# A change to a kernel

A Trainium2 kernel in Tile. Each change is traced through the code before it is run; then its result is given, and at the end why.

## The inputs

The reference program's inputs, by name, type and shape:

~~~text
x: float32 [4, 512, 512]
ctx_512: float32 [4, 512, 128]
L0_xattn_q_norm_w: float32 [512]
L0_xattn_k_norm_w: float32 [128]
L0_xattn_w_out: float32 [512, 512]
L0_ffn_W_router: float32 [512, 8]
L0_ffn_W_gate: float32 [512, 1376]
L0_ffn_W_up: float32 [512, 1376]
L0_ffn_W_down: float32 [1376, 512]
L0_ffn_sA_gate: float32 [512, 8]
L0_ffn_sB_gate: float32 [8, 1376]
L0_ffn_sA_up: float32 [512, 8]
L0_ffn_sB_up: float32 [8, 1376]
L0_ffn_sA_down: float32 [1376, 8]
L0_ffn_sB_down: float32 [8, 512]
L0_ffn_A_gate: float32 [8, 512, 8]
L0_ffn_B_gate: float32 [8, 8, 1376]
L0_ffn_A_up: float32 [8, 512, 8]
L0_ffn_B_up: float32 [8, 8, 1376]
L0_ffn_A_down: float32 [8, 1376, 8]
L0_ffn_B_down: float32 [8, 8, 512]
L0_ffn_expert_bias: float32 [8]
L1_xattn_W_k: float32 [128, 128]
L1_xattn_b_k: float32 [128]
L1_xattn_ln_gamma: float32 [512]
L1_xattn_ln_beta: float32 [512]
L1_ffn_router_w: float32 [64, 512]
L1_ffn_w_gate: float32 [64, 512, 192]
L1_ffn_w_up: float32 [64, 512, 192]
L1_ffn_w_down: float32 [64, 192, 512]
~~~

## The kernel

This version passes the check below. Parts that the changes do not touch are left out, as marked.

~~~python
import math
from contextlib import ExitStack
import concourse.bass as bass
import concourse.tile as tile
from concourse import mybir
from concourse.masks import make_causal_mask, make_identity
from concourse._compat import with_exitstack
F32 = mybir.dt.float32
F32R = mybir.dt.float32r
BF16 = mybir.dt.bfloat16
F16 = mybir.dt.float16
I32 = mybir.dt.int32
AF = mybir.ActivationFunctionType
ALU = mybir.AluOpType
AX = mybir.AxisListType
P = 128
B, T, C = 4, 512, 512
CK = 128
NT = B * T // P
TB = T // P
NC = C // P
NG, NN, HD = 4, 4, 32
NE0, RANK, DFF = 8, 8, 1376
RE = RANK * NE0 + RANK
FCH = [(f, min(P, DFF - f)) for f in range(0, DFF, P)]
NE, TOPK, F, CAP = 64, 8, 192, 128
ROWS = B * T + CAP
TINY = 2.0**-126
XE = C + NE
GROUPS = [(0, 1, 2), (3, 4, 5), (6, 7, 8), (9, 10)]
WA = 104
AHEAD = 10
RZ = P - RE
@with_exitstack
def kernel_body(ctx: ExitStack, tc: tile.TileContext, a: dict, out: bass.AP):
    nc = tc.nc
    pool = lambda name, bufs, **kw: tc.tile_pool(name=name, bufs=bufs, **kw)
    PSUM = bass.MemoryType.PSUM
    cst = ctx.enter_context(pool("cst", 1))
    sm = ctx.enter_context(pool("sm", 4))
    dram = ctx.enter_context(pool("dram", 1, space=bass.MemoryType.DRAM))
    ident = cst.tile([P, P], F32, name="ident")
    make_identity(nc, ident)
    nhalf = cst.tile([P, 8], F32, name="nhalf")
    nc.gpsimd.memset(nhalf, -0.5)
    def rpow(dst, src, eps):
        n = src.shape[1]
        e = sm.tile([P, 8], F32, tag="rpow", name="rpow")
        nc.vector.tensor_scalar(e[:, :n], src, eps, None, ALU.add)
        nc.gpsimd.tensor_tensor(dst, e[:, :n], nhalf[:, :n], ALU.pow)
    def moments(src, n=1):
        mv = sm.tile([P, n, 2], F32, tag=f"mv{n}", name="mv")
        for i, s in enumerate(src):
            st = sm.tile([P, 6], F32, tag="st", name="st")
            nc.vector.bn_stats(st, s)
            nc.vector.bn_aggr(mv[:, i, :], st)
        return mv
    def split(hi, lo, src):
        nc.scalar.copy(hi, src)
        nc.vector.tensor_tensor(lo, src, hi.bitcast(F32), ALU.subtract)
    def products(to, left, right, start, stop):
        pairs = ((0, 0), (0, 1), (1, 0))
        for k, (m, n) in enumerate(pairs):
            nc.tensor.matmul(to, left[m], right[n], start=start and k == 0, stop=stop and k == 2)
    xd = [dram.tile([P, TB, C], F32, name=f"xd{b}") for b in range(B)]
    wp = ctx.enter_context(pool("wp", 1))
    su_ctx = ExitStack()
    su = su_ctx.enter_context(pool("su", 1))
    araw = su.tile([P, NC, WA + RE], F32, tag="araw", name="araw")
    nc.gpsimd.memset(araw[:, :, RE:WA], 0.0)
    nc.scalar.dma_start(araw[:, :, :RE], a["a_gate"].rearrange("(c p) r -> p c r", p=P))
    nc.scalar.dma_start(araw[:, :, 96:WA], a["L0_ffn_W_router"].rearrange("(c p) e -> p c e", p=P))
    nc.scalar.dma_start(araw[:, :, WA:], a["a_up"].rearrange("(c p) r -> p c r", p=P))
    A = wp.tile([P, 2, NC, WA + RE], F32R, name="A")
    split(A[:, 0], A[:, 1], araw)
    bs = dram.tile([2, 2, P, DFF], F32R, name="bs").bitcast(F32)
    for k, name in enumerate(("b_gate", "b_up")):
        braw = su.tile([RE, DFF], F32, tag="braw", name="braw")
        nc.scalar.dma_start(braw, a[name])
        bh = su.tile([RE, 2, DFF], F32R, tag="bh", name="bh")
        split(bh[:, 0], bh[:, 1], braw)
        bf = bh.bitcast(F32)
        nc.scalar.dma_start(bs[k, 0, :RE], bf[:, 0])
        nc.scalar.dma_start(bs[k, 0, RE:], bf[:RZ, 0])
        nc.scalar.dma_start(bs[k, 1, :RE], bf[:, 1])
        nc.scalar.dma_start(bs[k, 1, RE : 2 * RE - RZ], bf[RZ:, 0])
    bdr = su.tile([RE, C], F32, tag="bdr", name="bdr")
    nc.scalar.dma_start(bdr, a["b_down"])
    bd = wp.tile([RE, 2, C], F32R, name="bd")
    split(bd[:, 0], bd[:, 1], bdr)
    su_ctx.close()
    at = ExitStack()
    ap = at.enter_context(pool("ap", 1))
    pa = at.enter_context(pool("pa", 2, space=PSUM))
    PA_BUFS = {"s": 2, "st": 2, "av": 1, "den": 1, "tr": 2}
    def bank(tag):
        return pa.tile([P, 512], F32, tag=tag, name=f"ps_{tag}", bufs=PA_BUFS[tag])
    mask = ap.tile([P, 512], F32, name="mask")
    nc.gpsimd.memset(mask[:, : 512 - P], 0.0)
    make_causal_mask(nc, mask[:, 512 - P :], mask_val=-1e30)
    identb = ap.tile([P, P], BF16, name="identb")
    nc.vector.tensor_copy(identb, ident)
    maskT = ap.tile([P, P], BF16, name="maskT")
    nc.gpsimd.memset(maskT, 0.0)
# ... lines 105 to 107 left out
    sel = ap.tile([P, NG, HD], F32, name="sel")
    nc.gpsimd.memset(sel, 0.0)
    for g in range(NG):
        nc.gpsimd.memset(sel[:, g, g : g + 1], 1.0)
    rope = ap.tile([P, 2, TB, HD // 2], F32, name="rope")
    nc.sync.dma_start(rope, a["rope"].rearrange("s (i p) d -> p s i d", p=P))
    cos = ap.tile([P, TB, HD], F32, name="cos")
    sin = ap.tile([P, TB, HD], F32, name="sin")
    for s in range(2):
        half = slice(s * HD // 2, (s + 1) * HD // 2)
        nc.vector.tensor_copy(cos[:, :, half], rope[:, 0])
        nc.vector.tensor_scalar(sin[:, :, half], rope[:, 1], 2.0 * s - 1.0, None, ALU.mult)
    qw = ap.tile([P, C], F32, name="qw")
    nc.gpsimd.dma_start(qw, a["L0_xattn_q_norm_w"].partition_broadcast(P))
    nc.vector.tensor_scalar(qw, qw, 1.0 / math.sqrt(HD), None, ALU.mult)
    kw = ap.tile([P, CK], F32, name="kw")
    nc.gpsimd.dma_start(kw, a["L0_xattn_k_norm_w"].partition_broadcast(P))
    def roped(dst, src, cs, sn, dims):
        tmp = ap.tile([P, C], F32, tag="rtmp", name="rtmp")
        h2 = HD // 2
        s4 = src.rearrange("p (h s d) -> p h s d", s=2, d=h2)
        t4 = tmp.rearrange("p (h s d) -> p h s d", s=2, d=h2)
        for s in range(2):
            half = slice(s * h2, (s + 1) * h2)
            nc.gpsimd.tensor_tensor(dims(t4[:, :, s, :]), dims(s4[:, :, 1 - s, :]), sn(half), ALU.mult)
        view = lambda t: dims(t.rearrange("p (h d) -> p h d", d=HD))
        nc.vector.tensor_tensor(view(src), view(src), cs(slice(0, HD)), ALU.mult)
        nc.vector.tensor_tensor(dst, src, tmp, ALU.add)
    wo = None
    NH = NG * NN
    K4 = 3 * HD + 2
    state = {}
    def queries(b):
        rows = slice(b * T, (b + 1) * T)
        x = ap.tile([P, TB, C], F32, tag="x", name="x")
        nc.sync.dma_start(x, a["x"][rows, :].rearrange("(i p) c -> p i c", p=P))
        ct = ap.tile([P, TB, CK], F32, tag="ct", name="ct", bufs=3)
        nc.sync.dma_start(ct, a["ctx_512"][rows, :].rearrange("(i p) c -> p i c", p=P))
        sq = ap.tile([P, TB, CK], F32, tag="sq", name="sq")
        nc.vector.tensor_tensor(sq, ct, ct, ALU.mult)
        rk = sm.tile([P, TB], F32, tag="rk", name="rk")
        nc.vector.tensor_reduce(rk, sq, AX.X, ALU.add)
        nc.vector.tensor_scalar(rk, rk, 1.0 / CK, None, ALU.mult)
        rpow(rk, rk, 1e-5)
        kn = ap.tile([P, TB, CK], F32, tag="sq", name="kn")
        nc.gpsimd.tensor_tensor(kn, ct, rk.unsqueeze(2).to_broadcast([P, TB, CK]), ALU.mult)
        nc.gpsimd.tensor_tensor(kn, kn, kw.unsqueeze(1).to_broadcast([P, TB, CK]), ALU.mult)
        kr = ap.tile([P, TB * CK], F32, tag="kr", name="kr")
        per = lambda t: t.rearrange("p (i h) d -> p i h d", i=TB)
        roped(
            kr, kn.rearrange("p i c -> p (i c)"),
            lambda half: cos[:, :, half].unsqueeze(2).to_broadcast([P, TB, NG, half.stop - half.start]),
            lambda half: sin[:, :, half].unsqueeze(2).to_broadcast([P, TB, NG, half.stop - half.start]),
            per,
        )
        tr = bank("tr")
        for i in range(TB):
            nc.tensor.transpose(tr[:, i * P : (i + 1) * P], kr[:, i * P : (i + 1) * P], ident)
        kT = ap.tile([P, 2, T], F32R, tag="hl", name="kT", bufs=2)
        split(kT[:, 0], kT[:, 1], tr)
        k4 = ap.tile([K4, NG, T], F32R, tag="k4", name="k4", bufs=2)
        nc.gpsimd.memset(k4[3 * HD :].bitcast(F32), 1.0)
        kf, k4f = kT.bitcast(F32), k4.bitcast(F32)
        for g in range(NG):
            gs = slice(g * HD, (g + 1) * HD)
            for r, s in enumerate((0, 0, 1)):
                nc.sync.dma_start(k4f[r * HD : (r + 1) * HD, g, :], kf[gs, s, :])
        mv = moments([x[:, i, :] for i in range(TB)], TB)
        rstd = sm.tile([P, TB], F32, tag="rstd4", name="rstd4")
        rpow(rstd, mv[:, :, 1], 1e-5)
        fac = sm.tile([P, TB], F32, tag="fac", name="fac")
        nc.vector.tensor_tensor(fac, rstd, rstd, ALU.mult)
        nc.vector.tensor_tensor(fac, fac, mv[:, :, 1], ALU.mult)
        rpow(fac, fac, 1e-5)
        nc.vector.tensor_tensor(fac, fac, rstd, ALU.mult)
        nb = sm.tile([P, TB], F32, tag="nb4", name="nb4")
        nc.vector.scalar_tensor_tensor(nb, mv[:, :, 0], -1.0, fac, ALU.mult, ALU.mult)
        qr = ap.tile([P, TB, C], F32, tag="qr", name="qr")
        for i in range(TB):
            xq = ap.tile([P, C], F32, tag="xq", name="xq", bufs=2)
            nc.scalar.activation(xq, x[:, i, :], AF.Identity, bias=nb[:, i : i + 1], scale=fac[:, i : i + 1])
            nc.gpsimd.tensor_tensor(xq, xq, qw, ALU.mult)
            roped(
                qr[:, i, :], xq,
                lambda half: cos[:, i, half].unsqueeze(1).to_broadcast([P, NH, half.stop - half.start]),
                lambda half: sin[:, i, half].unsqueeze(1).to_broadcast([P, NH, half.stop - half.start]),
                lambda t: t,
            )
        state[b] = {"ct": ct, "k4": k4, "qr": qr}
    def turned_queries(b, g):
        qr = state[b]["qr"]
        tr = bank("tr")
        for i in range(TB):
            nc.tensor.transpose(tr[:, i * P : (i + 1) * P], qr[:, i, g * P : (g + 1) * P], ident)
        qT = ap.tile([P, 2, T], F32R, tag="hl", name="qT", bufs=2)
        split(qT[:, 0], qT[:, 1], tr)
        q4 = ap.tile([K4, NN, T], F32R, tag="q4", name="q4", bufs=4)
        qf, q4f = qT.bitcast(F32), q4.bitcast(F32)
        for n in range(NN):
            ns = slice(n * HD, (n + 1) * HD)
            for r, s in enumerate((0, 1, 0)):
                nc.sync.dma_start(q4f[r * HD : (r + 1) * HD, n, :], qf[ns, s, :])
        state[b, g] = {"q4": q4, "m": sm.tile([P, TB, NN], F32, tag="m", name="m"), "pt": {}}
    def maxima(b, g, n):
        st, k4 = state[b, g], state[b]["k4"]
        for i in range(TB):
            w = (i + 1) * P
            s = bank("s")
            nc.tensor.matmul(
                s[:, :w], st["q4"][: 3 * HD, n, i * P : w], k4[: 3 * HD, g, :w], start=True, stop=True
            )
            junk = ap.tile([P, 512], F32, tag="junk", name="junk")
            nc.vector.tensor_tensor_reduce(
                junk[:, :w], s[:, :w], mask[:, 512 - w :], 1.0, -3e38, ALU.add, ALU.max, st["m"][:, i, n : n + 1]
            )
    def below(b, g):
        st = state[b, g]
        hl = sm.tile([P, TB, 2, NN], F32R, tag="mhl", name="mhl")
        nc.vector.tensor_scalar(hl[:, :, 0, :], st["m"], -1.0, None, ALU.mult)
        nc.vector.scalar_tensor_tensor(
            hl[:, :, 1, :], st["m"], -1.0, hl[:, :, 0, :].bitcast(F32), ALU.mult, ALU.subtract
        )
        tr = bank("tr")
        hf = hl.bitcast(F32).rearrange("p i s n -> p i (s n)")
        for i in range(TB):
            nc.tensor.transpose(tr[: 2 * NN, i * P : (i + 1) * P], hf[:, i, :], ident)
        mT = ap.tile([2 * NN, T], F32R, tag="mT", name="mT", bufs=2)
        nc.scalar.copy(mT, tr[: 2 * NN, :])
        for s in range(2):
            nc.sync.dma_start(
                st["q4"].bitcast(F32)[3 * HD + s : 3 * HD + s + 1], mT.bitcast(F32)[s * NN : (s + 1) * NN, :]
            )
    koff = [0, 512, 1024, 896]
    def exponentials(b, g, n):
        st, k4 = state[b, g], state[b]["k4"]
        pt = ap.tile([P, 1280], F32, tag="pt", name="pt", bufs=8)
        for lo, hi, kcs in ((0, 512, (0,)), (512, 1024, (1, 3)), (1024, 1280, (2,))):
            s = bank("st")
            for kc in kcs:
                o, w = koff[kc] - lo, T - kc * P
                nc.tensor.matmul(
                    s[:, o : o + w], k4[:, g, kc * P : (kc + 1) * P], st["q4"][:, n, kc * P :], start=True, stop=False
                )
                nc.tensor.matmul(s[:, o : o + P], identb, maskT, start=False, stop=True)
            nc.scalar.activation(pt[:, lo:hi], s[:, : hi - lo], AF.Exp)
        st["pt"][n] = pt
    def weighted(b, g, kc):
        st, sb = state[b, g], state[b]
        if kc == 0:
            st["av"] = bank("av")
            if g == 0:
                sb["den"] = bank("den")
        for to, by in ((st["av"], sb["ct"][:, kc, g * HD : (g + 1) * HD]), (sb["den"], sel[:, g, :])):
            den = to is sb["den"]
            for n in range(NN):
                nc.tensor.matmul(
                    to[n * HD : (n + 1) * HD, kc * P :], by,
                    st["pt"][n][:, koff[kc] : koff[kc] + T - kc * P],
                    start=kc == 0 and (g == 0 or not den), stop=kc == TB - 1 and (g == NG - 1 or not den),
                )
        if kc == TB - 1:
            st["avs"] = ap.tile([P, T], F32, tag="avs", name="avs", bufs=4)
            nc.scalar.copy(st["avs"], st["av"])
            del st["pt"], st["av"]
    def outputs(b):
        sb = state[b]
        den = ap.tile([P, T], F32, tag="dens", name="dens")
        nc.scalar.copy(den, sb["den"])
        tr = bank("tr")
        for i in range(TB):
            nc.tensor.transpose(tr[:, i * P : (i + 1) * P], den[:, i * P : (i + 1) * P], ident)
        inv = sm.tile([P, TB, NG, NN], F32, tag="inv", name="inv")
        for i in range(TB):
            nc.vector.reciprocal(
                inv[:, i], tr[:, i * P : (i + 1) * P].rearrange("p (n r) -> p r n", r=HD)[:, :NG, :]
            )
        aT = ap.tile([P, 2, NG, T], F32R, tag="aT", name="aT")
        for g in range(NG):
            wide = ap.tile([P, TB, NN, HD], F32, tag="widei", name="widei")
            tr = bank("tr")
            for i in range(TB):
                nc.vector.tensor_copy(wide[:, i], inv[:, i, g, :].unsqueeze(2).to_broadcast([P, NN, HD]))
                nc.tensor.transpose(tr[:, i * P : (i + 1) * P], wide[:, i].rearrange("p n d -> p (n d)"), ident)
            avs = state[b, g]["avs"]
            nc.vector.tensor_tensor(avs, tr, avs, ALU.mult)
            split(aT[:, 0, g], aT[:, 1, g], avs)
        for i in range(TB):
            x = ap.tile([P, C], F32, tag="xr", name="xr", bufs=2)
            nc.sync.dma_start(x, a["x"][b * T + i * P : b * T + (i + 1) * P, :])
            po = bank("tr")
            for g in range(NG):
                products(
                    po, [aT[:, s, g, i * P : (i + 1) * P] for s in range(2)], [wo[:, s, g] for s in range(2)],
                    g == 0, g == NG - 1,
                )
            nc.vector.tensor_tensor(x, po, x, ALU.add)
            nc.sync.dma_start(xd[b][:, i, :], x)
    queries(0)
    wo = ap.tile([P, 2, NG, C], F32R, name="wo")
    for g in range(NG):
        wor = ap.tile([P, C], F32, tag="junk", name="wor")
        nc.sync.dma_start(wor, a["w_out"][g * P : (g + 1) * P, :])
        split(wo[:, 0, g], wo[:, 1, g], wor)
    steps = [(b, g) for b in range(B) for g in range(NG)]
    SA = 2
    turned_queries(*steps[0])
    for k in range(-SA, len(steps) + 1):
        m = k + SA
        if 0 <= m < len(steps) and steps[m][1] == 0 and steps[m][0] + 1 < B:
            queries(steps[m][0] + 1)
        if m + 1 < len(steps):
            turned_queries(*steps[m + 1])
        for n in range(NN):
            if 0 <= k - 1:
                weighted(*steps[k - 1], n)
            if 0 <= k < len(steps):
                exponentials(*steps[k], n)
            if m < len(steps):
                maxima(*steps[m], n)
        if m < len(steps):
            below(*steps[m])
        if 0 <= k - 1 and steps[k - 1][1] == NG - 1:
            outputs(steps[k - 1][0])
    at.close()
    l1 = ExitStack()
    xp = l1.enter_context(pool("xp", 2, side="right"))
    lp = l1.enter_context(pool("lp", 1, side="right"))
    ps = ctx.enter_context(pool("ps", 2, space=PSUM))
    ff = ExitStack()
    fp = ff.enter_context(pool("fp", 1))
    PS_BUFS = {"gu": 3, "zd": 1, "po": 2, "l1": 2}
    def bank(tag):
        return ps.tile([P, 512], F32, tag=tag, name=f"ps_{tag}", bufs=PS_BUFS[tag])
    def transposed(dst, src, tag):
        tr = bank(tag)
        for c in range(NC):
            nc.tensor.transpose(tr[:, c * P : (c + 1) * P], src[:, c * P : (c + 1) * P], ident)
        split(dst[:, 0], dst[:, 1], tr.rearrange("p (c t) -> p c t", t=P))
    eb = fp.tile([P, NE0], F32, name="eb")
    nc.gpsimd.dma_start(eb, a["L0_ffn_expert_bias"].partition_broadcast(P))
    lower = fp.tile([P, NE0, NE0], F32, name="lower")
    nc.gpsimd.memset(lower, 0.0)
    for e in range(1, NE0):
        nc.gpsimd.memset(lower[:, e, :e], 1.0)
    wscr = [dram.tile([P, 2, 2, NC, P], F32R, name=f"wscr{j}") for j in range(len(FCH))]
    dscr = [dram.tile([P, 2, C + RE], F32R, name=f"dscr{j}") for j in range(len(FCH))]
    raws = {}
    def raw_tile(j):
        raws[j] = lp.tile([P, TB * XE], F32, tag="xe", name="raw") if j % 2 else lp.tile([P, 2 * NC * T], F32, tag="lT", name="raw")
    def wide(b, j):
        f, n = FCH[j]
        w = fp.tile([P, 2, 2, NC, P], F32R, tag="w", name="w", bufs=2)
        bw = fp.tile([P, 2, 2, P], F32R, tag="bw", name="bw", bufs=2)
        if b == 0:
            raw = raws[j][:, : 2 * NC * P].rearrange("p (k c f) -> p k c f", k=2, c=NC)
            for k, name in enumerate(("L0_ffn_W_gate", "L0_ffn_W_up")):
                nc.sync.dma_start(
                    raw[:, k, :, :n], a[name][:, f : f + n].rearrange("(c p) f -> p c f", p=P)
                )
            for k in range(2):
                split(w[:, 0, k, :, :n], w[:, 1, k, :, :n], raw[:, k, :, :n])
            nc.sync.dma_start(wscr[j].bitcast(F32)[:, :, :, :, :n], w.bitcast(F32)[:, :, :, :, :n])
        else:
            nc.sync.dma_start(w.bitcast(F32)[:, :, :, :, :n], wscr[j].bitcast(F32)[:, :, :, :, :n])
        bwf = bw.bitcast(F32)
        nc.sync.dma_start(bwf[:, :, 0, :n], bs[:, 0, :, f : f + n].rearrange("k p f -> p k f"))
        k1 = 2 * RE - RZ
        nc.sync.dma_start(bwf[:k1, :, 1, :n], bs[:, 1, :k1, f : f + n].rearrange("k p f -> p k f"))
        return w, bw
    def down(b, j):
        f, n = FCH[j]
        d = fp.tile([P, 2, C + RE], F32R, tag="d", name="d", bufs=4)
        if b == 0:
            raw = raws[j][:, 2 * NC * P : 2 * NC * P + C + RE]
            nc.sync.dma_start(raw[:n, :C], a["L0_ffn_W_down"][f : f + n, :])
            nc.sync.dma_start(raw[:n, C:], a["a_down"][f : f + n, :])
            split(d[:n, 0], d[:n, 1], raw[:n])
            nc.sync.dma_start(dscr[j].bitcast(F32)[:n], d.bitcast(F32)[:n])
        else:
            nc.sync.dma_start(d.bitcast(F32)[:n], dscr[j].bitcast(F32)[:n])
        return d
    def normed(b):
        x = xp.tile([P, TB, C], F32, tag="x", name="x")
        nc.scalar.dma_start(x, xd[b])
        hT = fp.tile([P, 2, NC, T], F32R, tag="hT", name="hT")
        mv = moments([x[:, i, :] for i in range(TB)], TB)
        r = sm.tile([P, TB], F32, tag="rstd4", name="rstd4")
        rpow(r, mv[:, :, 1], 1e-5)
        for i in range(TB):
            h = lp.tile([P, C], F32, tag="h", name="h", bufs=2)
            nc.vector.tensor_scalar(h, x[:, i, :], mv[:, i, 0:1], r[:, i : i + 1], ALU.subtract, ALU.mult)
            transposed(hT[:, :, :, i * P : (i + 1) * P], h, "l1")
        return x, hT
    def ranks(lgT):
        lg = bank("zd")
        for i in range(TB):
            nc.tensor.transpose(
                lg[:, i * NE0 : (i + 1) * NE0], lgT[96:WA, i * P : (i + 1) * P], ident[96:WA, 96:WA]
            )
        shape = [P, TB * NE0, NE0]
        s = sm.tile([P, TB, NE0], F32, tag="s", name="s")
        nc.scalar.activation(s.rearrange("p i e -> p (i e)"), lg[:, : TB * NE0], AF.Sigmoid)
        bi = sm.tile([P, TB, NE0], F32, tag="bi", name="bi")
        nc.vector.tensor_tensor(bi, s, eb.unsqueeze(1).to_broadcast([P, TB, NE0]), ALU.add)
        gt = fp.tile(shape, F32, tag="gt", name="gt")
        eq = fp.tile(shape, F32, tag="eq", name="eq")
# ... lines 414 to 421 left out
        w = sm.tile([P, TB, NE0], F32, tag="w", name="w")
# ... lines 423 to 427 left out
        den = sm.tile([P, TB], F32, tag="den", name="den")
# ... lines 429 to 431 left out
        we = fp.tile([P, TB, RE], F32, tag="we", name="we")
        nc.gpsimd.memset(we[:, :, RE - RANK :], 1.0 / RANK)
        tr = bank("zd")
# ... lines 435 to 441 left out
        wT = fp.tile([RE, T], F32, tag="wT", name="wT")
        nc.scalar.copy(wT, tr[:RE, :])
        return wT
    def feed_forward(b, x, hT):
        zs = []
        for lo, hi in ((0, WA), (WA, WA + RE)):
# ... lines 448 to 454 left out
        lgT = fp.tile([WA, T], F32, tag="lgT", name="lgT")
        nc.scalar.copy(lgT[96:WA, :], zs[0][96:WA, :])
        wT = ranks(lgT)
        z0 = fp.tile([P, 2, T], F32R, tag="z0", name="z0")
        z1 = fp.tile([P, 2, T], F32R, tag="z1", name="z1")
        zl = fp.tile([RE, 2, T], F32R, tag="zl", name="zl")
        for k in range(2):
            zf = fp.tile([RE, T], F32, tag="zf", name="zf")
# ... lines 463 to 466 left out
        k1 = 2 * RE - RZ
# ... lines 468 to 470 left out
        for group in GROUPS:
            hids, ds = {}, {}
            for j in group:
# ... lines 474 to 489 left out
                sg = fp.tile([P, T], F32, tag="sg", name="sg", bufs=2)
                nc.scalar.activation(sg[:n, :], gu[0][:n, :], AF.Silu)
                nc.vector.tensor_tensor(sg[:n, :], gu[1][:n, :], sg[:n, :], ALU.mult)
                hid = fp.tile([P, 2, T], F32R, tag="hid", name="hid", bufs=4)
# ... lines 494 to 499 left out
            if last in group:
                zf = fp.tile([RE, T], F32, tag="zf", name="zf")
                nc.vector.tensor_tensor(zf, zd[:RE, :], wT, ALU.mult)
                zw = fp.tile([RE, 2, T], F32R, tag="zw", name="zw")
# ... lines 504 to 516 left out
    def loaded(shape, src, name):
        raw = lp.tile(shape, F32, name=name)
        nc.scalar.dma_start(raw, src)
        return raw
    def halves(raw, shape, name):
        t = lp.tile([shape[0], 2] + shape[1:], F32R, name=name)
        split(t[:, 0], t[:, 1], raw)
        return t
# ... lines 525 to 527 left out
    gam = lp.tile([P, T], F32, name="gam")
    nc.gpsimd.dma_start(gam, a["L1_xattn_ln_gamma"].partition_broadcast(P))
    bet = lp.tile([P, T], F32, name="bet")
    nc.gpsimd.dma_start(bet, a["L1_xattn_ln_beta"].partition_broadcast(P))
    def counted(shape, pattern, base, mult, name, dtype=F32):
        i = lp.tile(shape, I32, tag="cnt_i", name="cnt_i")
        nc.gpsimd.iota(i, pattern=pattern, base=base, channel_multiplier=mult)
        t = lp.tile(shape, dtype, name=name)
        nc.vector.tensor_copy(t, i)
        return t
# ... lines 538 to 542 left out
    ones = lp.tile([P, P], BF16, name="ones")
    nc.gpsimd.memset(ones, 1.0)
    upto = lp.tile([P, P], BF16, name="upto")
# ... lines 546 to 548 left out
    count = lp.tile([P, NE], BF16, name="count")
    nc.gpsimd.memset(count, 0.0)
    got = lp.tile([CAP, NE], F32, name="got")
    nc.gpsimd.memset(got, 0.0)
    table = dram.tile([ROWS, XE], F32, name="table")
    zero = lp.tile([P, TB, XE], F32, tag="xe", name="zero")
# ... lines 555 to 557 left out
    def layer1(b, x):
        rows = slice(b * T, (b + 1) * T)
        cb = lp.tile([P, TB, CK], F32, tag="cb", name="cb")
        nc.scalar.dma_start(cb, a["ctx_512"][rows, :].rearrange("(i p) c -> p i c", p=P))
        tr = bank("l1")
        for i in range(TB):
            nc.tensor.transpose(tr[:, i * P : (i + 1) * P], cb[:, i, :], ident)
        cT = lp.tile([CK, 2, T], F32R, tag="cT", name="cT")
# ... lines 566 to 568 left out
        kvf = lp.tile([CK, T], F32, tag="kvf", name="kvf")
        nc.scalar.activation(kvf, pk, AF.Identity, bias=bcol)
        kvT = lp.tile([CK, 2, T], F32R, tag="kvT", name="kvT")
        split(kvT[:, 0], kvT[:, 1], kvf)
        tr = bank("l1")
        for i in range(TB):
            nc.tensor.transpose(tr[:, i * P : (i + 1) * P], kvf[:, i * P : (i + 1) * P], ident)
        kv = lp.tile([P, 2, TB, CK], F32R, tag="kv", name="kv")
        split(kv[:, 0], kv[:, 1], tr.rearrange("p (i d) -> p i d", d=CK))
        hT = lp.tile([P, 2, NC, T], F32R, tag="lT", name="lT")
        mv = moments([x[:, i, :] for i in range(TB)], TB)
        r = sm.tile([P, TB], F32, tag="rstd4", name="rstd4")
        rpow(r, mv[:, :, 1], 1e-5)
        for i in range(TB):
            h = lp.tile([P, C], F32, tag="h", name="h", bufs=2)
            nc.vector.tensor_scalar(h, x[:, i, :], mv[:, i, 0:1], r[:, i : i + 1], ALU.subtract, ALU.mult)
            transposed(hT[:, :, :, i * P : (i + 1) * P], h, "l1")
        po = bank("l1")
        for c in range(NC):
            products(po, [kv[:, s, c] for s in range(2)], [hT[:, s, c] for s in range(2)], c == 0, c == NC - 1)
        of = lp.tile([CK, T], F32, tag="kvf", name="of")
        nc.scalar.mul(of, po, C ** -0.5)
        oT = lp.tile([CK, 2, T], F32R, tag="cT", name="oT")
        split(oT[:, 0], oT[:, 1], of)
        xe = lp.tile([P, TB, XE], F32, tag="xe", name="xe")
        mv2 = sm.tile([P, TB, 2], F32, tag="mv2", name="mv2")
        for i in range(TB):
# ... lines 596 to 600 left out
            rstd = sm.tile([P, 1], F32, tag="rstd", name="rstd")
            rpow(rstd, mv[:, 0, 1:2], 1e-6)
            nb = sm.tile([P, 1], F32, tag="nb", name="nb")
            nc.vector.tensor_scalar(nb, mv[:, 0, 0:1], rstd, -1.0, ALU.mult, ALU.mult)
            s = lp.tile([P, T], F32, tag="s", name="s", bufs=2)
            nc.scalar.activation(s, sim, AF.Identity, bias=nb, scale=rstd)
            nc.gpsimd.tensor_tensor(s, s, gam, ALU.mult)
            mx = sm.tile([P, 1], F32, tag="mx", name="mx")
            nc.vector.tensor_tensor_reduce(s, s, bet, 1.0, -3e38, ALU.add, ALU.max, mx)
            nmx = sm.tile([P, 1], F32, tag="nmx", name="nmx")
            nc.vector.tensor_scalar(nmx, mx, -1.0, None, ALU.mult)
            tot = sm.tile([P, 1], F32, tag="tot", name="tot")
# ... lines 613 to 615 left out
            st = sm.tile([P, 6], F32, tag="st", name="st")
# ... lines 617 to 619 left out
        hT = lp.tile([P, 2, NC, T], F32R, tag="lT", name="lT")
        r = sm.tile([P, TB], F32, tag="rstd4", name="rstd4")
# ... lines 622 to 631 left out
        lgT = lp.tile([NE, T], F32, tag="kvf", name="lgT")
        nc.scalar.copy(lgT, lg[:NE, :])
        tr = bank("l1")
        for i in range(TB):
            nc.tensor.transpose(tr[:, i * NE : (i + 1) * NE], lgT[:, i * P : (i + 1) * P], ident[:NE, :NE])
        tr = tr[:, : TB * NE].rearrange("p (i e) -> p i e", e=NE)
        wide4 = lambda t: t.unsqueeze(2).to_broadcast([P, TB, NE])
        mx = sm.tile([P, TB], F32, tag="mx4", name="mx4")
        nc.vector.tensor_reduce(mx, tr, AX.X, ALU.max)
        pe = lp.tile([P, TB, NE], F32, tag="pe", name="pe")
        nc.vector.tensor_tensor(pe, tr, wide4(mx), ALU.subtract)
        nc.scalar.activation(pe, pe, AF.Exp)
        tot = sm.tile([P, TB], F32, tag="tot4", name="tot4")
# ... lines 645 to 648 left out
        m8 = sm.tile([P, TB, TOPK], F32, tag="m8", name="m8")
        rest = lp.tile([P, TB, NE], F32, tag="rest", name="rest")
# ... lines 651 to 653 left out
        den = sm.tile([P, TB], F32, tag="den4", name="den4")
# ... lines 655 to 660 left out
        ch = lp.tile([P, TB, NE], BF16, tag="ch", name="ch")
# ... lines 662 to 670 left out
        key = lp.tile([P, TB, NE], F32, tag="key", name="key")
# ... lines 672 to 675 left out
        k8 = sm.tile([P, TB, TOPK], F32, tag="k8", name="k8")
        for i in range(TB):
            nc.vector.max(k8[:, i, :], key[:, i, :])
        e8 = sm.tile([P, TB, TOPK], F32, tag="e8", name="e8")
        nc.vector.tensor_scalar(e8, k8, 100.5, 1.0 / 256, ALU.subtract, ALU.mult)
        nc.vector.tensor_scalar(e8, e8, 1.5 * 2.0**23, 1.5 * 2.0**23, ALU.add, ALU.subtract)
        p8 = sm.tile([P, TB, TOPK], F32, tag="p8", name="p8")
        nc.vector.scalar_tensor_tensor(p8, e8, -256.0, k8, ALU.mult, ALU.add)
        put = bank("l1")
        for i in range(TB):
            at_slot = lp.tile([P, TOPK, CAP], F16, tag="at_slot", name="at_slot")
# ... lines 687 to 690 left out
            of_expert = lp.tile([P, TOPK, NE], F16, tag="of_expert", name="of_expert", bufs=2)
# ... lines 692 to 696 left out
            for k in range(TOPK):
                nc.tensor.matmul(
                    put[:, :NE], at_slot[:, k, :], of_expert[:, k, :],
                    start=(i == 0 and k == 0), stop=(i == TB - 1 and k == TOPK - 1),
                )
        nc.vector.tensor_tensor(got, put[:, :NE], got, ALU.add)
    FH = F // 2
    def weights(e):
        gu = mw.tile([P, 2, NC, F], F32, tag="gu", name="gu")
        d = mw.tile([FH, 2, C], F32, tag="d", name="d")
        nc.sync.dma_start(gu[:, 0], a["L1_ffn_w_gate"][e].rearrange("(p c) f -> p c f", c=NC))
        nc.sync.dma_start(gu[:, 1], a["L1_ffn_w_up"][e].rearrange("(p c) f -> p c f", c=NC))
        nc.sync.dma_start(d, a["L1_ffn_w_down"][e].rearrange("(c p) o -> p c o", c=2))
        return gu, d
    xh = normed(0)
    for b in range(B):
        feed_forward(b, *xh)
        x = xh[0]
        if b + 1 < B:
            xh = normed(b + 1)
        else:
            ff.close()
            mw = ctx.enter_context(pool("mw", AHEAD, reuse_waits="tile"))
            ws = [weights(e) for e in range(AHEAD)]
        layer1(b, x)
    fill = sm.tile([CAP, NE], F32, tag="fill", name="fill", bufs=1)
    nc.vector.tensor_scalar(fill, got, 0.5, empty, ALU.is_lt, ALU.mult)
    idx = cst.tile([CAP, NE], I32, name="idx")
    nc.vector.scalar_tensor_tensor(idx, got, -1.0, fill, ALU.add, ALU.add)
    l1.close()
    mo = ctx.enter_context(pool("mo", 2, side="right"))
    def gather(e):
        xg = mo.tile([CAP, XE], F32, tag="xg", name="xg", bufs=4)
        nc.gpsimd.indirect_dma_start(
            out=xg, out_offset=None, in_=table,
            in_offset=bass.IndirectOffsetOnAxis(ap=idx[:, e : e + 1], axis=0),
        )
        return xg
    def splits(gu, d):
        w = mo.tile([P, 2, 2, NC, F], F32R, tag="w", name="w")
        split(w[:, 0], w[:, 1], gu)
        wd = mo.tile([FH, 2, 2, C], F32R, tag="wd", name="wd", bufs=3)
        nc.gpsimd.tensor_scalar(wd[:, 0], d, 1.0, 1.0, ALU.mult, ALU.mult)
        nc.vector.tensor_tensor(wd[:, 1], d, wd[:, 0].bitcast(F32), ALU.subtract)
        return w, wd
    def turned(xg):
        tr = bank("l1")
        xv = xg[:, :C].rearrange("s (p c) -> s c p", c=NC)
        for c in range(NC):
            nc.tensor.transpose(tr[:, c * P : (c + 1) * P], xv[:, c, :], ident)
        xT = mo.tile([P, 2, NC, CAP], F32R, tag="xT", name="xT")
        split(xT[:, 0], xT[:, 1], tr.rearrange("p (c s) -> p c s", s=CAP))
        return xT
    def hidden(xT, w):
        m = bank("gu")[:, : 2 * F].rearrange("s (k f) -> s k f", f=F)
        for c in range(NC):
            products(m, [xT[:, s, c] for s in range(2)], [w[:, s, :, c, :] for s in range(2)], c == 0, c == NC - 1)
        h = mo.tile([CAP, F], F32, tag="hm", name="hm")
        nc.scalar.activation(h, m[:, 0], AF.Silu)
        nc.vector.tensor_tensor(h, m[:, 1], h, ALU.mult)
        return h
    def turned_hidden(h):
        tr = bank("zd")
        for c in range(2):
            nc.tensor.transpose(tr[:FH, c * P : (c + 1) * P], h[:, c * FH : (c + 1) * FH], ident)
        hT = mo.tile([FH, 2, 2, CAP], F32R, tag="hmT", name="hmT")
        split(hT[:, 0], hT[:, 1], tr[:FH, : 2 * CAP].rearrange("p (c s) -> p c s", s=CAP))
        return hT
    def result(e, xg, hT, wd):
        po = bank("po")
        for c in range(2):
            products(po, [hT[:, s, c] for s in range(2)], [wd[:, s, c] for s in range(2)], c == 0, c == 1)
        y = mo.tile([CAP, C], F32, tag="y", name="y")
        nc.scalar.mul(y, po, xg[:, C + e : C + e + 1])
        nc.gpsimd.indirect_dma_start(
            out=out, out_offset=bass.IndirectOffsetOnAxis(ap=idx[:, e : e + 1], axis=0),
            in_=y, in_offset=None, compute_op=ALU.add,
        )
# ... lines 775 to 790 left out
_INS = [
# ... lines 792 to 796 left out
def kernel(**inputs):
# ... lines 798 to 808 left out
    for n in ("gate", "up", "down"):
        A, Bm = v[f"L0_ffn_A_{n}"], v[f"L0_ffn_B_{n}"]
        A = A.transpose(1, 0, 2).reshape(A.shape[1], NE0 * RANK)
        v[f"a_{n}"] = np.concatenate([A, v[f"L0_ffn_sA_{n}"]], axis=1)
        v[f"b_{n}"] = np.concatenate([Bm.reshape(NE0 * RANK, -1), v[f"L0_ffn_sB_{n}"]], axis=0)
    inv = np.float32(1.0) / np.float32(10000.0) ** (np.arange(0, HD, 2, dtype=np.float32) / np.float32(HD))
# ... lines 815 to 818 left out
    for name in _INS:
        x = np.ascontiguousarray(v[name])
        arrays[f"in_{name}_dram"] = x
        args[name] = nc.dram_tensor(f"in_{name}_dram", x.shape, _mybir.dt.from_np(x.dtype), kind="ExternalInput").ap()
    o = nc.dram_tensor("out_0_dram", (ROWS, C), F32, kind="ExternalOutput").ap()
# ... lines 824 to 828 left out
~~~

## The check

Each version is built for the chip and then run in the instruction-level simulator with its race detector on. The run must end, and the outputs must be finite and agree with the reference within bounds. A version can fail by a data race, a semaphore race, a deadlock, NaN or inf, wrong values, a read of memory that it has not written, or a refusal by the build. The simulator fills memory that was never written with NaN and refuses most reads of bytes that still belong to an earlier tile. Tile gives a tile its slot at its first write; tiles of one tag take their slots in the order in which the code first writes them, while other ready work may be reordered; a deadlock over slots is found when the kernel is built.

## Change 1, to the kernel above

~~~diff
--- before.py
+++ after.py
@@ -64,38 +64,13 @@
             nc.tensor.matmul(to, left[m], right[n], start=start and k == 0, stop=stop and k == 2)
     xd = [dram.tile([P, TB, C], F32, name=f"xd{b}") for b in range(B)]
     wp = ctx.enter_context(pool("wp", 1))
-    su_ctx = ExitStack()
-    su = su_ctx.enter_context(pool("su", 1))
-    araw = su.tile([P, NC, WA + RE], F32, tag="araw", name="araw")
-    nc.gpsimd.memset(araw[:, :, RE:WA], 0.0)
-    nc.scalar.dma_start(araw[:, :, :RE], a["a_gate"].rearrange("(c p) r -> p c r", p=P))
-    nc.scalar.dma_start(araw[:, :, 96:WA], a["L0_ffn_W_router"].rearrange("(c p) e -> p c e", p=P))
-    nc.scalar.dma_start(araw[:, :, WA:], a["a_up"].rearrange("(c p) r -> p c r", p=P))
-    A = wp.tile([P, 2, NC, WA + RE], F32R, name="A")
-    split(A[:, 0], A[:, 1], araw)
-    bs = dram.tile([2, 2, P, DFF], F32R, name="bs").bitcast(F32)
-    for k, name in enumerate(("b_gate", "b_up")):
-        braw = su.tile([RE, DFF], F32, tag="braw", name="braw")
-        nc.scalar.dma_start(braw, a[name])
-        bh = su.tile([RE, 2, DFF], F32R, tag="bh", name="bh")
-        split(bh[:, 0], bh[:, 1], braw)
-        bf = bh.bitcast(F32)
-        nc.scalar.dma_start(bs[k, 0, :RE], bf[:, 0])
-        nc.scalar.dma_start(bs[k, 0, RE:], bf[:RZ, 0])
-        nc.scalar.dma_start(bs[k, 1, :RE], bf[:, 1])
-        nc.scalar.dma_start(bs[k, 1, RE : 2 * RE - RZ], bf[RZ:, 0])
-    bdr = su.tile([RE, C], F32, tag="bdr", name="bdr")
-    nc.scalar.dma_start(bdr, a["b_down"])
-    bd = wp.tile([RE, 2, C], F32R, name="bd")
-    split(bd[:, 0], bd[:, 1], bdr)
-    su_ctx.close()
     at = ExitStack()
-    ap = at.enter_context(pool("ap", 1))
+    ap = at.enter_context(pool("ap", 1, reuse_waits="tile"))
     pa = at.enter_context(pool("pa", 2, space=PSUM))
     PA_BUFS = {"s": 2, "st": 2, "av": 1, "den": 1, "tr": 2}
     def bank(tag):
         return pa.tile([P, 512], F32, tag=tag, name=f"ps_{tag}", bufs=PA_BUFS[tag])
-    mask = ap.tile([P, 512], F32, name="mask")
+    mask = ap.tile([P, 512], BF16, name="mask")
     nc.gpsimd.memset(mask[:, : 512 - P], 0.0)
     make_causal_mask(nc, mask[:, 512 - P :], mask_val=-1e30)
     identb = ap.tile([P, P], BF16, name="identb")
@@ -139,7 +114,7 @@
     state = {}
     def queries(b):
         rows = slice(b * T, (b + 1) * T)
-        x = ap.tile([P, TB, C], F32, tag="x", name="x")
+        x = ap.tile([P, TB, C], F32, tag="x", name="x", bufs=2)
         nc.sync.dma_start(x, a["x"][rows, :].rearrange("(i p) c -> p i c", p=P))
         ct = ap.tile([P, TB, CK], F32, tag="ct", name="ct", bufs=3)
         nc.sync.dma_start(ct, a["ctx_512"][rows, :].rearrange("(i p) c -> p i c", p=P))
@@ -182,18 +157,17 @@
         nc.vector.tensor_tensor(fac, fac, rstd, ALU.mult)
         nb = sm.tile([P, TB], F32, tag="nb4", name="nb4")
         nc.vector.scalar_tensor_tensor(nb, mv[:, :, 0], -1.0, fac, ALU.mult, ALU.mult)
-        qr = ap.tile([P, TB, C], F32, tag="qr", name="qr")
-        for i in range(TB):
-            xq = ap.tile([P, C], F32, tag="xq", name="xq", bufs=2)
-            nc.scalar.activation(xq, x[:, i, :], AF.Identity, bias=nb[:, i : i + 1], scale=fac[:, i : i + 1])
+        for i in range(TB):
+            xq = x[:, i, :]
+            nc.scalar.activation(xq, xq, AF.Identity, bias=nb[:, i : i + 1], scale=fac[:, i : i + 1])
             nc.gpsimd.tensor_tensor(xq, xq, qw, ALU.mult)
             roped(
-                qr[:, i, :], xq,
+                xq, xq,
                 lambda half: cos[:, i, half].unsqueeze(1).to_broadcast([P, NH, half.stop - half.start]),
                 lambda half: sin[:, i, half].unsqueeze(1).to_broadcast([P, NH, half.stop - half.start]),
                 lambda t: t,
             )
-        state[b] = {"ct": ct, "k4": k4, "qr": qr}
+        state[b] = {"ct": ct, "k4": k4, "qr": x}
     def turned_queries(b, g):
         qr = state[b]["qr"]
         tr = bank("tr")
@@ -207,7 +181,7 @@
             ns = slice(n * HD, (n + 1) * HD)
             for r, s in enumerate((0, 1, 0)):
                 nc.sync.dma_start(q4f[r * HD : (r + 1) * HD, n, :], qf[ns, s, :])
-        state[b, g] = {"q4": q4, "m": sm.tile([P, TB, NN], F32, tag="m", name="m"), "pt": {}}
+        state[b, g] = {"q4": q4, "m": sm.tile([P, TB, NN], F32, tag="m", name="m"), "pt": {}, "sum": {}}
     def maxima(b, g, n):
         st, k4 = state[b, g], state[b]["k4"]
         for i in range(TB):
@@ -216,7 +190,7 @@
             nc.tensor.matmul(
                 s[:, :w], st["q4"][: 3 * HD, n, i * P : w], k4[: 3 * HD, g, :w], start=True, stop=True
             )
-            junk = ap.tile([P, 512], F32, tag="junk", name="junk")
+            junk = ap.tile([P, 512], BF16, tag="junk", name="junk")
             nc.vector.tensor_tensor_reduce(
                 junk[:, :w], s[:, :w], mask[:, 512 - w :], 1.0, -3e38, ALU.add, ALU.max, st["m"][:, i, n : n + 1]
             )
@@ -251,90 +225,127 @@
                 nc.tensor.matmul(s[:, o : o + P], identb, maskT, start=False, stop=True)
             nc.scalar.activation(pt[:, lo:hi], s[:, : hi - lo], AF.Exp)
         st["pt"][n] = pt
+        sm_ = ap.tile([P, T - P], F32, tag="sum", name="sum", bufs=6)
+        nc.gpsimd.tensor_tensor(sm_, pt[:, P:T], pt[:, T : 2 * T - P], ALU.add)
+        for kc in (2, 3):
+            o = (kc - 1) * P
+            nc.gpsimd.tensor_tensor(sm_[:, o:], sm_[:, o:], pt[:, koff[kc] : koff[kc] + T - kc * P], ALU.add)
+        st["sum"][n] = sm_
     def weighted(b, g, kc):
         st, sb = state[b, g], state[b]
         if kc == 0:
             st["av"] = bank("av")
-            if g == 0:
-                sb["den"] = bank("den")
-        for to, by in ((st["av"], sb["ct"][:, kc, g * HD : (g + 1) * HD]), (sb["den"], sel[:, g, :])):
-            den = to is sb["den"]
-            for n in range(NN):
-                nc.tensor.matmul(
-                    to[n * HD : (n + 1) * HD, kc * P :], by,
-                    st["pt"][n][:, koff[kc] : koff[kc] + T - kc * P],
-                    start=kc == 0 and (g == 0 or not den), stop=kc == TB - 1 and (g == NG - 1 or not den),
-                )
+        for n in range(NN):
+            nc.tensor.matmul(
+                st["av"][n * HD : (n + 1) * HD, kc * P :], sb["ct"][:, kc, g * HD : (g + 1) * HD],
+                st["pt"][n][:, koff[kc] : koff[kc] + T - kc * P], start=kc == 0, stop=kc == TB - 1,
+            )
         if kc == TB - 1:
             st["avs"] = ap.tile([P, T], F32, tag="avs", name="avs", bufs=4)
             nc.scalar.copy(st["avs"], st["av"])
-            del st["pt"], st["av"]
-    def outputs(b):
+    def summed(b, g):
+        st, sb = state[b, g], state[b]
+        if g == 0:
+            sb["den"] = bank("den")
+        for lo, hi in ((0, P), (P, T)):
+            for n in range(NN):
+                by = st["pt"][n][:, :P] if lo == 0 else st["sum"][n]
+                nc.tensor.matmul(
+                    sb["den"][n * HD : (n + 1) * HD, lo:hi], sel[:, g, :], by,
+                    start=g == 0 and lo == 0, stop=g == NG - 1 and hi == T
+                )
+        del st["pt"], st["av"], st["sum"]
+    def inverses(b):
         sb = state[b]
-        den = ap.tile([P, T], F32, tag="dens", name="dens")
+        den = ap.tile([P, T], F32, tag="sq", name="dens")
         nc.scalar.copy(den, sb["den"])
         tr = bank("tr")
         for i in range(TB):
             nc.tensor.transpose(tr[:, i * P : (i + 1) * P], den[:, i * P : (i + 1) * P], ident)
-        inv = sm.tile([P, TB, NG, NN], F32, tag="inv", name="inv")
-        for i in range(TB):
-            nc.vector.reciprocal(
-                inv[:, i], tr[:, i * P : (i + 1) * P].rearrange("p (n r) -> p r n", r=HD)[:, :NG, :]
-            )
-        aT = ap.tile([P, 2, NG, T], F32R, tag="aT", name="aT")
+        sb["inv"] = sm.tile([P, TB, NG, NN], F32, tag="inv", name="inv")
+        nc.vector.reciprocal(
+            sb["inv"], tr.rearrange("p (i n r) -> p i r n", i=TB, r=HD)[:, :, :NG, :]
+        )
+        sb["aT"] = ap.tile([P, 2, NG, T], F32R, tag="aT", name="aT")
+    def scaled(b, g):
+        sb = state[b]
+        inv = ap.tile([P, TB, NN, HD], F32, tag="kr", name="inv")
+        nc.scalar.copy(inv, sb["inv"][:, :, g, :].unsqueeze(3).to_broadcast([P, TB, NN, HD]))
+        tr = bank("tr")
+        for i in range(TB):
+            nc.tensor.transpose(tr[:, i * P : (i + 1) * P], inv[:, i].rearrange("p n d -> p (n d)"), ident)
+        avs = state[b, g]["avs"]
+        nc.vector.tensor_tensor(avs, tr, avs, ALU.mult)
+        split(sb["aT"][:, 0, g], sb["aT"][:, 1, g], avs)
+    def output(b, i):
+        aT = state[b]["aT"]
+        x = ap.tile([P, C], F32, tag="xr", name="xr", bufs=2)
+        nc.sync.dma_start(x, a["x"][b * T + i * P : b * T + (i + 1) * P, :])
+        po = bank("tr")
         for g in range(NG):
-            wide = ap.tile([P, TB, NN, HD], F32, tag="widei", name="widei")
-            tr = bank("tr")
-            for i in range(TB):
-                nc.vector.tensor_copy(wide[:, i], inv[:, i, g, :].unsqueeze(2).to_broadcast([P, NN, HD]))
-                nc.tensor.transpose(tr[:, i * P : (i + 1) * P], wide[:, i].rearrange("p n d -> p (n d)"), ident)
-            avs = state[b, g]["avs"]
-            nc.vector.tensor_tensor(avs, tr, avs, ALU.mult)
-            split(aT[:, 0, g], aT[:, 1, g], avs)
-        for i in range(TB):
-            x = ap.tile([P, C], F32, tag="xr", name="xr", bufs=2)
-            nc.sync.dma_start(x, a["x"][b * T + i * P : b * T + (i + 1) * P, :])
-            po = bank("tr")
-            for g in range(NG):
-                products(
-                    po, [aT[:, s, g, i * P : (i + 1) * P] for s in range(2)], [wo[:, s, g] for s in range(2)],
-                    g == 0, g == NG - 1,
+            products(
+                po, [aT[:, s, g, i * P : (i + 1) * P] for s in range(2)], [wo[:, s, g] for s in range(2)],
+                g == 0, g == NG - 1,
+            )
+        nc.vector.tensor_tensor(x, po, x, ALU.add)
+        nc.sync.dma_start(xd[b][:, i, :], x)
+    A = wp.tile([P, 2, NC, WA + RE], F32R, name="A")
+    bd = wp.tile([RE, 2, C], F32R, name="bd")
+    def low_ranks():
+        for c in range(0, NC, 2):
+            raw = ap.tile([P, 2, WA + RE], F32, tag="kr", name="araw")
+            nc.gpsimd.memset(raw[:, :, RE:96], 0.0)
+            for lo, n, name in ((0, RE, "a_gate"), (96, NE0, "L0_ffn_W_router"), (WA, RE, "a_up")):
+                nc.sync.dma_start(
+                    raw[:, :, lo : lo + n], a[name][c * P : (c + 2) * P, :].rearrange("(c p) r -> p c r", p=P)
                 )
-            nc.vector.tensor_tensor(x, po, x, ALU.add)
-            nc.sync.dma_start(xd[b][:, i, :], x)
+            split(A[:, 0, c : c + 2], A[:, 1, c : c + 2], raw)
+        raw = ap.tile([RE, C], F32, tag="kr", name="bdr")
+        nc.sync.dma_start(raw, a["b_down"])
+        split(bd[:, 0], bd[:, 1], raw)
     queries(0)
     wo = ap.tile([P, 2, NG, C], F32R, name="wo")
     for g in range(NG):
-        wor = ap.tile([P, C], F32, tag="junk", name="wor")
+        wor = ap.tile([P, C], F32, tag="xr", name="wor", bufs=2)
         nc.sync.dma_start(wor, a["w_out"][g * P : (g + 1) * P, :])
         split(wo[:, 0, g], wo[:, 1, g], wor)
     steps = [(b, g) for b in range(B) for g in range(NG)]
     SA = 2
+    late = []
     turned_queries(*steps[0])
-    for k in range(-SA, len(steps) + 1):
+    for k in range(-SA, len(steps) + 3):
         m = k + SA
         if 0 <= m < len(steps) and steps[m][1] == 0 and steps[m][0] + 1 < B:
             queries(steps[m][0] + 1)
         if m + 1 < len(steps):
             turned_queries(*steps[m + 1])
+        if k == 0:
+            low_ranks()
         for n in range(NN):
-            if 0 <= k - 1:
-                weighted(*steps[k - 1], n)
+            if m < len(steps):
+                maxima(*steps[m], n)
             if 0 <= k < len(steps):
                 exponentials(*steps[k], n)
-            if m < len(steps):
-                maxima(*steps[m], n)
+            if 0 <= k - 1 < len(steps):
+                weighted(*steps[k - 1], n)
+            if late:
+                late.pop(0)()
         if m < len(steps):
             below(*steps[m])
-        if 0 <= k - 1 and steps[k - 1][1] == NG - 1:
-            outputs(steps[k - 1][0])
+        if 0 <= k - 1 < len(steps):
+            summed(*steps[k - 1])
+            b, g = steps[k - 1]
+            if g == NG - 1:
+                late = [lambda b=b: inverses(b)]
+                late += [lambda b=b, g=g: scaled(b, g) for g in range(NG)]
+                late += [lambda b=b, i=i: output(b, i) for i in range(TB)]
     at.close()
     l1 = ExitStack()
-    xp = l1.enter_context(pool("xp", 2, side="right"))
-    lp = l1.enter_context(pool("lp", 1, side="right"))
-    ps = ctx.enter_context(pool("ps", 2, space=PSUM))
+    xp = l1.enter_context(pool("xp", 2, side="right", reuse_waits="tile"))
+    lp = l1.enter_context(pool("lp", 1, side="right", reuse_waits="tile"))
+    ps = ctx.enter_context(pool("ps", 2, space=PSUM, reuse_waits="tile"))
     ff = ExitStack()
-    fp = ff.enter_context(pool("fp", 1))
+    fp = ff.enter_context(pool("fp", 1, reuse_waits="tile"))
     PS_BUFS = {"gu": 3, "zd": 1, "po": 2, "l1": 2}
     def bank(tag):
         return ps.tile([P, 512], F32, tag=tag, name=f"ps_{tag}", bufs=PS_BUFS[tag])
@@ -350,6 +361,7 @@
     for e in range(1, NE0):
         nc.gpsimd.memset(lower[:, e, :e], 1.0)
     wscr = [dram.tile([P, 2, 2, NC, P], F32R, name=f"wscr{j}") for j in range(len(FCH))]
+    bscr = [dram.tile([P, 2, 2, P], F32R, name=f"bscr{j}") for j in range(len(FCH))]
     dscr = [dram.tile([P, 2, C + RE], F32R, name=f"dscr{j}") for j in range(len(FCH))]
     raws = {}
     def raw_tile(j):
@@ -370,9 +382,19 @@
         else:
             nc.sync.dma_start(w.bitcast(F32)[:, :, :, :, :n], wscr[j].bitcast(F32)[:, :, :, :, :n])
         bwf = bw.bitcast(F32)
-        nc.sync.dma_start(bwf[:, :, 0, :n], bs[:, 0, :, f : f + n].rearrange("k p f -> p k f"))
         k1 = 2 * RE - RZ
-        nc.sync.dma_start(bwf[:k1, :, 1, :n], bs[:, 1, :k1, f : f + n].rearrange("k p f -> p k f"))
+        if b == 0:
+            raw = fp.tile([RE, 2, P], F32, tag="braw", name="braw", bufs=2)
+            for k, name in enumerate(("b_gate", "b_up")):
+                nc.sync.dma_start(raw[:, k, :n], a[name][:, f : f + n])
+            split(bw[:RE, :, 0, :n], bw[:RE, :, 1, :n], raw[:, :, :n])
+            nc.sync.dma_start(bwf[RE:, :, 0, :n], bwf[:RZ, :, 0, :n])
+            nc.sync.dma_start(bwf[RE:k1, :, 1, :n], bwf[RZ:RE, :, 0, :n])
+            nc.sync.dma_start(bscr[j].bitcast(F32)[:k1, :, :, :n], bwf[:k1, :, :, :n])
+            nc.sync.dma_start(bscr[j].bitcast(F32)[k1:, :, 0, :n], bwf[k1:, :, 0, :n])
+        else:
+            nc.sync.dma_start(bwf[:k1, :, :, :n], bscr[j].bitcast(F32)[:k1, :, :, :n])
+            nc.sync.dma_start(bwf[k1:, :, 0, :n], bscr[j].bitcast(F32)[k1:, :, 0, :n])
         return w, bw
     def down(b, j):
         f, n = FCH[j]
@@ -724,7 +746,7 @@
     idx = cst.tile([CAP, NE], I32, name="idx")
     nc.vector.scalar_tensor_tensor(idx, got, -1.0, fill, ALU.add, ALU.add)
     l1.close()
-    mo = ctx.enter_context(pool("mo", 2, side="right"))
+    mo = ctx.enter_context(pool("mo", 2, side="right", reuse_waits="tile"))
     def gather(e):
         xg = mo.tile([CAP, XE], F32, tag="xg", name="xg", bufs=4)
         nc.gpsimd.indirect_dma_start(
~~~

### Trace

**1. The hunks, in order.**
- The setup pool `su` goes, with `araw`, the DRAM tensor `bs`, and the loads of `A` and `bd`.
- `ap` gets `reuse_waits="tile"`; `mask` becomes BF16.
- `x` gets `bufs=2`; `qr` and `xq` become views of `x`, rotated in place.
- `state[b, g]` gains `"sum"`; `junk` becomes BF16.
- `exponentials` adds GpSimd sums, tag `sum`, 6 slots, [128, 384].
- `weighted` loses the `den` matmuls; `summed` holds them.
- `outputs` becomes `inverses`, `scaled` and `output`, with tags `sq` and `kr` reused.
- `low_ranks` fills `A` and `bd` through tag `kr`; `wor` moves to `xr`.
- The step loop is reordered, gains the `late` list, and ends at `len(steps) + 3`.
- `xp`, `lp`, `ps`, `fp` and `mo` get `reuse_waits`; `bscr` and `braw` are added, and `wide` builds `bw` itself.

**2. Does in-place rotation lose a value?** `roped(xq, xq, ...)` first writes `tmp` from both swapped halves of `src`, then multiplies `src` by cosine, then adds `tmp`. Both GpSimd products read `src` before the Vector multiply overwrites it, and Tile tracks that write-after-read. `x(2)` takes the slot of `x(0)`; it is written at m=4, k=2. The last reader of `x(0)` is `turned_queries(0,3)`, called at m=2. No later code needs the old rows: `output` reloads `x` from DRAM.

**3. Are six `sum` slots enough?** In trip k=1, `sum(0,0..3)` are alive until `summed(0)` at the trip's end. `sum(1,0)` and `sum(1,1)` take slots 4 and 5, and `sum(1,2)` needs the slot of `sum(0,0)`. That waits for the matmuls of `summed(0)`. Does `summed(0)` need anything behind that wait? It needs `sum(0,*)`, `pt(0,*)` and the `den` bank. The TensorE work between them (step 1 exponentials, step 0 weighted, step 3 maxima, `below`) does not read `sum(1,2)`, and GpSimd has only further sums there. `pt` has 8 slots, which step 0 and step 1 fill exactly. No cycle forms.

**4. Sum contents.** `pt[:, 128:512]` is key chunk 0 for queries 128 on; `pt[:, 512:896]` is chunk 1, width 384. Chunk 2: `o=128`, columns 1024:1280, width 256. Chunk 3: `o=256`, columns 896:1024, width 128. All match `koff`. Operands are SBUF, legal for GpSimd.

**5. `den` accumulation bits.** At g=0 `start` is true only for columns 0:128 in each of the four quadrants. The PSUM page of the Trainium skill says such a matmul clears the bits of the whole bank in the quadrants written, so columns 128:512 then overwrite without `start`. The `lo == 0` matmuls come first, and TensorE matmuls run in program order. Later groups add. The last `stop` is at g=3, `hi == T`, for each quadrant.

**6. Inverses and scaling.** The view `p (i n r) -> p i r n` has 4·4·32=512 columns and gives [128,4,4,4] after `:NG`, equal to `inv`. The ScalarE copy widens it to [128,4,4,32] in a `kr` slot of 512 floats. `avs` has 4 slots: `avs(1,0)` is written at k=5, n=3, and `scaled(0,0)`, popped at k=5, n=1, reads `avs(0,0)` first.

**7. `low_ranks`.** The memset covers 72:96, the DMAs 0:72, 96:104 and 104:176, so every byte of `raw` is written. Two trips of c fill four chunks. `bd` gets 72 rows.

**8. `wide`.** RE=72, RZ=56, k1=88. `bwf[72:128]` gets rows 0:56 of the high part, and `bwf[72:88]` of the low part gets high rows 56:72, as `bs` had. `bscr` keeps 88 rows of both parts and rows 88:128 of the high part; the reload names those same ranges. The readers of `bw` are left out, but these are the ranges the earlier loads filled.

**9. Space and dtypes.** In `ap`, `qr` (8 KiB), `xq` (4), `dens` (2), `widei` (2) and half of `mask` and `junk` (1 each) leave; a second `x` (8) and `sum` (9) come. The total shrinks by 1 KiB. BF16 holds 0 and about -1e30; `junk` is not read, and the maximum goes to an F32 column. The Trainium skill does not say whether a builder check objects to the BF16 elementwise output.

**10. Does `late` empty in every case?** Each batch holds 1 + 4 + 4 = 9 closures. A trip pops at most one per n, so 4. For b=0 the batch is set at the end of k=4; k=5 pops `inverses` and `scaled` 0 to 2, k=6 pops `scaled` 3 and `output` 0 to 2, k=7 pops `output(0,3)`. It is empty before k=8 sets the next. Batches 1 and 2 likewise have three trips each.

For b=3, step 15 is reached at k=16, and the batch is set at that trip's end, after its pops. `range(-SA, len(steps) + 3)` is `range(-2, 19)`, so only k=17 and k=18 remain: 8 pops. They run `inverses`, four `scaled`, and `output(3,0)` to `output(3,2)`.

The ninth, `output(3,3)`, stays in the list. The next line is `at.close()`, and no printed line drains `late`.

**11. Who else writes those bytes?** `xd[b][:, i, :]` is written only by `nc.sync.dma_start(xd[b][:, i, :], x)` in `output`. So `xd[3][:, 3, :]` is never written. `normed(3)` runs `nc.scalar.dma_start(x, xd[b])` over the whole tile, and reads 128×512 floats that no instruction wrote. That holds on every schedule. `bn_stats` on `x[:, 3, :]` would then spread NaN to the last 128 tokens.

**12. Weighing.** The one fault found is certain: a DRAM tile a quarter unwritten, read in the second phase. The read itself comes before any NaN in a result, so an unwritten read is forecast first, with NaN as the neighbouring label. A build refusal over the BF16 output is only possible.

Verdict before the run: it reads memory that it has not written, or goes out of bounds (chance of passing: 3 in 100).

### Result

The version produced NaN or inf.

~~~text
NonfiniteError: xd3_73 has 65536 nan elements, 25%
~~~

## Trying a fix

Step 10 found this fault, and step 11 names the bytes. The 65536 NaN elements of xd3_73 are the 128 × 512 floats of `xd[3][:, 3, :]`, one of `TB` = 4 slices, hence 25%. The loop bound must allow the ninth pop after k=16, which needs k=19.

~~~diff
--- before.py
+++ after.py
@@ -314,5 +314,5 @@
     late = []
     turned_queries(*steps[0])
-    for k in range(-SA, len(steps) + 3):
+    for k in range(-SA, len(steps) + 4):
         m = k + SA
         if 0 <= m < len(steps) and steps[m][1] == 0 and steps[m][0] + 1 < B:
~~~

The range now ends at k=19, whose first pop runs `output(3, 3)`, so all four slices of `xd[3]` are written before `at.close()`. The added trip starts no other work: m is 21, and both tests on k fail. It adds no tile tag and no space, only one further use of `xr` and `tr`. The remaining risk is a second fault in the rewritten second phase that the NaN hid, such as the `bw` copies or the pools with `reuse_waits`. Chance of passing: 88 in 100.

The patched version passed the check.

The run confirms that the missing call was the whole failure in the check; the patched version was not run on a chip. The patch cures the fault and gives up nothing of the change. The loop bound is not where the cure "must" go: emptying `late` just before `at.close()` would do too. The forecast's "both tests on k fail" miscounts: `k == 0`, `0 <= k < len(steps)` and `0 <= k - 1 < len(steps)` all fail.

## Why change 1 failed

The rule is from the code: every closure in `late` has to be popped before `at.close()`, since nothing printed drains the list afterwards. The kernel before the change was protected because `outputs` ran all four `i` at once, inside the trip that finished the batch.

A chip would be harmed: the code leaves the last 128 rows of batch 3 without their attention output, so layer 0 would read whatever HBM held there. Not run.

The trace in hindsight. Step 10 decided it, and step 11 followed the leftover closure to the bytes that no instruction writes.

Two details are off, and neither touches the cause. Step 10 gives batches 1 and 2 three trips each; they have four, since k=12 and k=16 pop before they set the next batch. Step 12 and the verdict put the unwritten read first, step 12 with NaN beside it, and that label missed: the check reported NaN.

The runs settle the doubt of steps 9 and 12 over the BF16 `mask` and `junk`: the failing version was built and ran, and the patched version keeps those lines and passed. Steps 2 to 8 raised no other fault, and the patched version has the same lines. Step 8 leaned on readers of `bw` that are left out.

To carry over. When work is moved into a list drained a fixed number per trip, divide the last batch's length by the pops per trip, round up, and check that the loop has at least that many trips after the batch is set, or that the rest is drained before the pools it uses close; here 9 closures at 4 a trip need 3.
